# A change to a kernel

A Trainium2 kernel in raw Bass. Each change is traced through the code before it is run; then its result is given, and at the end why.

## The inputs

From the reference program:

~~~python
kernel_name = 'mk_xattn_seq_d1_seqx_r2_51e4e8'
~~~

The reference program's inputs, by name, type and shape:

~~~text
x: float32 [4, 2048, 640]
ctx_768: float32 [4, 154, 384]
L0_xattn_Wq: float32 [640, 640]
L0_xattn_Wk: float32 [384, 640]
L0_xattn_Wv: float32 [384, 640]
L0_xattn_Wq_ca: float32 [4, 640]
L0_xattn_Wk_ca: float32 [384, 640]
L0_xattn_Wv_ca: float32 [384, 640]
L0_xattn_Wout: float32 [640, 640]
L0_xattn_b_out: float32 [640]
~~~

## The kernel

This version passes the check below. Parts that the changes do not touch are left out, as marked.

~~~python
from contextlib import ExitStack
import numpy as np
import concourse.bass as bass
from concourse import mybir
F32 = mybir.dt.float32
F32R = mybir.dt.float32r
ACT = mybir.ActivationFunctionType
ALU = mybir.AluOpType
AX_X = mybir.AxisListType.X
B, S, HID = 4, 2048, 640
HEADS, DH = 8, 80
CAD, TOK, CTX = 384, 4, 154
KEYS = CTX - TOK
SCALE = float(DH) ** -0.5
P = 128
KT = HID // P
CT = CAD // P
CHUNK = 512
CHUNKS = S // CHUNK
ST = CHUNK // P
NST = S // P
VW = DH + 1
REM = KEYS - P
GRP = 4
HT = HEADS * TOK
HALF = HID // 2
BH = B * HT
ROW_OF = np.linspace(0, CAD - 1, S).astype(np.int64)
WIN0 = [int(ROW_OF[CHUNK * i]) for i in range(CHUNKS)]
WIN = max(int(ROW_OF[CHUNK * i + CHUNK - 1]) - WIN0[i] + 1 for i in range(CHUNKS))
TILE_HEADS = [[h for h in range(HEADS) if h * DH < (j + 1) * P and (h + 1) * DH > j * P] for j in range(KT)]
PAIRS = [(j, h) for j in range(KT) for h in TILE_HEADS[j]]
PAIR_AT = {jh: n for n, jh in enumerate(PAIRS)}
BANK_HEADS = [[0, 1, 2], [3, 4, 5], [6, 7]]
def score_runs():
    runs = []
    for bank, heads in enumerate(BANK_HEADS):
        for j in range(KT):
            own = [h for h in TILE_HEADS[j] if h in heads]
            if own:
                runs.append((bank, j, own[0], len(own)))
    return runs
RUNS = score_runs()
SLOTS = S // P
def turns():
    order = [("x", 0, kt) for kt in range(KT)] + [("q", 0, j) for j in range(KT)] + [("gather", 0)]
    for s in range(SLOTS):
        c, t = divmod(s, ST)
        ahead = c + 1 < CHUNKS
        if t == ST - 1 and ahead:
            order += [("q", c + 1, j) for j in range(KT)]
        order += [("p", s, part) for part in range(3)]
        if ahead:
            order += [("x", c + 1, kt) for kt in X_TURNS[t]]
        if t == 0 and c:
            order.append(("gather", c))
        order += [("o", s, 0), ("o", s, 1)]
    used, copied, use, bank = [0, 0], [0, 0], {}, 1
    for name in order:
        bank = name[2] if name[0] == "o" else 1 - bank
        use[name] = (bank, used[bank], copied[bank])
        used[bank] += 1
        copied[bank] += name[0] != "o"
    return use, used, copied
X_TURNS = [[], [0, 1], [2, 3, 4], []]
T_USE, T_USED, T_COPIED = turns()
T_HIGH = {}
for _use in T_USE:
    if _use[0] in "xq":
        T_HIGH[_use] = len(T_HIGH)
T_HIGHS = len(T_HIGH)
START = 1
G_ORDER = [("x", 0, 0), ("x", 1, 1), ("x", 2, 0), ("x", 3, 1), ("x", 4, 0)]
G_USE, G_TOTAL = {}, [0, 0]
for _name, _n, _bank in G_ORDER:
    G_USE[(_name, _n, _bank)] = G_TOTAL[_bank]
    G_TOTAL[_bank] += 1
def constants():
# ... lines 79 to 95 left out
    spread = np.tile(np.eye(TOK, dtype=np.float32), (1, 3 * HEADS))
    return {"spread": spread, "ident": ident, "head_of": head_of, "block_of": block_of, "pick": pick, "rem_of": rem_of,
            "last_row": last_row, "hi_lo": hi_lo}
class Steps:
    def __init__(self, eng, sem, rounds, per_round):
        self.eng, self.sem, self.base, self.per_round, self.n = eng, sem, rounds * per_round, per_round, 0
    def done(self, instruction):
        instruction.then_inc(self.sem, 1)
        self.n += 1
        self.eng.wait_ge(self.sem, self.base + self.n)
    def close(self):
        assert self.n == self.per_round, (self.n, self.per_round)
def cross_attention(nc, x, ctx, Wq, Wk, Wv, Wq_ca, Wk_ca, Wv_ca, Wout, b_out,
                    c_ident, c_head_of, c_block_of, c_pick, c_rem_of, c_last_row, c_hi_lo, c_spread, out):
    with ExitStack() as stack:
        def sb(name, shape, dt=F32):
            return stack.enter_context(nc.sbuf_tensor(name, shape, dt))
        def sem(name):
            return stack.enter_context(nc.semaphore(name))
# ... lines 115 to 122 left out
        wo_h, wo_l = sb("wo_h", [P, KT, HID], F32R), sb("wo_l", [P, KT, HID], F32R)
        wg_h, wg_l = sb("wg_h", [P, KT, 3 * HT], F32R), sb("wg_l", [P, KT, 3 * HT], F32R)
        m2 = sb("m2", [VW, HEADS, B, HT + 1])
        vw2_b = sb("vw2_b", [3 * HT + 2, HID], F32R)
        vw2_all = nc.dram_tensor("vw2_all", (3 * HT + 2, B, HID), F32, kind="Internal").ap()
        xc = sb("xc", [P, 2 * ST, HID])
        xt_h, xt_l = sb("xt_h", [P, KT, CHUNK], F32R), sb("xt_l", [P, KT, CHUNK], F32R)
# ... lines 130 to 138 left out
        ctx_in = hsu
        enc_t = sb("enc_t", [P, CT, KEYS])
        unit_max = sb("unit_max", [P, 2, 2 * CT])
        row_max = sb("row_max", [P, 2, CT])
        z_rec = sb("z_rec", [WIN, CHUNKS])
        z_norm = sb("z_norm", [WIN, CHUNKS, HT])
        s2 = sb("s2", [WIN, CHUNKS, HT])
        s2_max = sb("s2_max", [WIN, CHUNKS * HEADS])
        p2 = sb("p2", [WIN, CHUNKS, HT])
        p2_rep = sb("p2_rep", [WIN, CHUNKS, 3, HT])
        p2_chunk = sb("p2_chunk", [WIN, 3 * HT])
        pick = sb("pick", [WIN, CHUNK])
        p2_rows = sb("p2_rows", [3 * HT + 2, CHUNK], F32R)
        keys_h, keys_l = sb("keys_h", [P, len(PAIRS), KEYS], F32R), sb("keys_l", [P, len(PAIRS), KEYS], F32R)
        v_main = sb("v_main", [P, HEADS, VW])
        v_rem = sb("v_rem", [GRP * REM, 2, GRP, VW])
        v_tail = sb("v_tail", [REM, HID])
        qt_h, qt_l = sb("qt_h", [P, KT, CHUNK], F32R), sb("qt_l", [P, KT, CHUNK], F32R)
        g = qt_l[0:3 * HT + 1, 0:CHUNKS, :].rearrange("p j s -> p (j s)")
        o_norm = sb("o_norm", [P, HID])
        probs = sb("probs", [P, HEADS, KEYS])
        probs_rem = sb("probs_rem", [P, HEADS, REM])
        probs_t = sb("probs_t", [P, HEADS + 2, P])
        neg_max = sb("neg_max", [P, 2, HEADS])
        o_rec = sb("o_rec", [P, HEADS])
        ot_h, ot_l = sb("ot_h", [P, HID], F32R), sb("ot_l", [P, HID], F32R)
        o_tile = sb("o_tile", [P, 2, HID])
        stage_w = xc[:, 0:KT, :]
        wq_t = [xc[:, KT + j, :] for j in range(3)] + [o_norm[:, :], probs_t[:, 5:10, :].rearrange("p a b -> p (a b)")]
        v2_bd = cawork[:, 0:KT * B * 3 * HT].rearrange("p (j b n) -> p j b n", j=KT, b=B)
        vw2 = xt_h[:, :, :].rearrange("p j s -> p (j s)").rearrange("p (b n) -> p b n", b=B)
        k2_bd = probs_t[:, 0:KT, :]
        wqca_in, bias_in, ca_rows = o_tile[0:TOK, 0, :], o_tile[3 * HT:3 * HT + 2, 0, :], o_tile[0:B * TOK, 1, 0:CAD]
        bias_tmp = o_tile[3 * HT:3 * HT + 2, 1, :]
        small_t = sb("small_t", [P, CT * B * TOK + KT * TOK])
        ca_t = small_t[:, 0:CT * B * TOK].rearrange("p (k n) -> p k n", k=CT)
        wqca_t = small_t[:, CT * B * TOK:].rearrange("p (k n) -> p k n", k=KT)
        kv2_t = sb("kv2_t", [P, 2, KT, B * TOK])
        wg_full = probs[:, 0:2, :].rearrange("p a b -> p (a b)")[:, 0:KT * HT].rearrange("p (k n) -> p k n", k=KT)
        ps_t = stack.enter_context(nc.psum_tensor("ps_t", [P, 2, 512], F32))
        ps_s = stack.enter_context(nc.psum_tensor("ps_s", [P, 3, 512], F32))
        ps_w = stack.enter_context(nc.psum_tensor("ps_w", [P, 3, 512], F32))
        ps_t_flat = ps_t[:, :, :].rearrange("p a b -> p (a b)")
        ps_s_flat = ps_s[:, :, :].rearrange("p a b -> p (a b)")
        ps_w_flat = ps_w[:, :, :].rearrange("p a b -> p (a b)")
        su_in, su_wout_in, su_pe, su_dve = sem("su_in"), sem("su_wout_in"), sem("su_pe"), sem("su_dve")
        dve_setup, dve_batch, dve_head, dve_p2, dve_tile = (
            sem("dve_setup"), sem("dve_batch"), sem("dve_head"), sem("dve_p2"), sem("dve_tile"))
        kv_in, enc_full, enc_ready, kv_full, keys_ready, vals_ready, v_rem_in = (
            sem("kv_in"), sem("enc_full"), sem("enc_ready"), sem("kv_full"), sem("keys_ready"),
            sem("vals_ready"), sem("v_rem_in"))
# ... lines 190 to 205 left out
        s_full, nmax_ready, p_ready, rem_ready = sem("s_full"), sem("nmax_ready"), sem("p_ready"), sem("rem_ready")
        ov_full, on_ready, ot_high, ot_low, y_full, ya_ready, y_ready = (
            sem("ov_full"), sem("on_ready"), sem("ot_high"), sem("ot_low"), sem("y_full"),
            sem("ya_ready"), sem("y_ready"))
# ... lines 210 to 213 left out
        SETUP_LOADS = 17
        KV_LOADS = 5
        block = stack.enter_context(nc.Block())
        def bank_of(use):
            return T_USE[use][0]
        def filled(b, use):
            return b * T_USED[T_USE[use][0]] + T_USE[use][1] + 1
        def before(b, use):
            return START + b * T_COPIED[T_USE[use][0]] + T_USE[use][2]
        def copied(b, use):
            return before(b, use) + 1
        def g_turn(n, use):
            return n * G_TOTAL[use[2]] + G_USE[use]
        @block.sync
        def _(sp):
# ... lines 229 to 240 left out
            for b in range(B):
                sp.dma_start(o_tile[b * TOK:(b + 1) * TOK, 1, 0:CAD], ctx[b, KEYS:CTX, :]).then_inc(su_in, 16)
            sp.wait_ge(su_dve, 2)
            sp.dma_start(stage_w, Wout.rearrange("(k p) n -> p k n", p=P)).then_inc(su_wout_in, 16)
# ... lines 245 to 247 left out
            with sp.Fori(0, B) as b:
# ... lines 249 to 256 left out
                def load_x(i, k):
                    sp.dma_start(xc[:, k * ST:(k + 1) * ST, :],
                                 x_rows[bass.ds(b * CHUNKS + i, 1)].rearrange("a p t n -> p (a t) n")).then_inc(xc_in[k], 16)
                def load_head(h, k):
                    sp.dma_start(xh[:, k, :, 0:DH],
                                 x_heads[bass.ds(b, 1), :, :, bass.ds(h * DH, DH)].rearrange("a p s d -> p (a s) d")).then_inc(xh_in[k], 16)
                sp.wait_ge(y_ready, START + b * NST)
                load_x(0, 0)
                load_x(1, 1)
                sp.dma_start(vw2_b[:, :].bitcast(F32), vw2_all[:, bass.ds(b, 1), :].rearrange("p a n -> p (a n)")).then_inc(vw2_in, 16)
                for i in range(2, CHUNKS):
                    sp.wait_ge(gt_full[0], (b * CHUNKS + i - 1) * G_TOTAL[0])
# ... lines 269 to 283 left out
                for c in range(CHUNKS):
                    if c:
                        sp.wait_ge(t_full[bank_of(("gather", c - 1))], filled(b, ("gather", c - 1)))
                    sp.dma_start(pick[:, :], c_pick[c]).then_inc(pick_in, 16)
                    if 1 <= c < CHUNKS - 1:
# ... lines 289 to 291 left out
        def _(pe):
            def mm(out, lhs, rhs, start, stop):
                return nc.tensor.matmul(out, lhs, rhs, start=start, stop=stop, skip_group_check=True)
            def mm3(out, lhs_h, lhs_l, rhs_h, rhs_l, start, stop):
                mm(out, lhs_h, rhs_h, start, False)
                mm(out, lhs_h, rhs_l, False, False)
                return mm(out, lhs_l, rhs_h, False, stop)
            def turned(out, in_):
                k = in_.shape[0]
                return nc.tensor.transpose(out, in_, ident[0:k, 0:k])
            pe.wait_ge(su_in, 16 * SETUP_LOADS)
            def turn_wq(dst, j):
                for k in range(KT):
                    last = turned(dst[:, k * P:(k + 1) * P], stage_w[:, k, j * P:(j + 1) * P])
                return last
# ... lines 307 to 341 left out
            def turn_x(k, kt, bank, full):
                for t in range(ST):
                    last = turned(ps_t[:, bank, t * P:(t + 1) * P], xc[:, k * ST + t, kt * P:(kt + 1) * P])
                last.then_inc(full[bank], 1)
            with pe.Fori(0, B) as b:
# ... lines 347 to 365 left out
                with pe.Fori(0, CHUNKS // 2) as ip:
                    for k in range(2):
# ... lines 368 to 370 left out
                        def turn_for_g(use):
                            pe.wait_ge(gt_free[use[2]], START + g_turn(n, use))
                            turn_x(k, use[1], use[2], gt_full)
                        turn_for_g(G_ORDER[0])
                        turn_for_g(G_ORDER[1])
                        for kt in range(KT):
# ... lines 377 to 380 left out
                            last = mm3(ps_w[0:3 * HT, 0, :], wg_h[:, kt, :], wg_l[:, kt, :], xt_h[:, kt, :],
                                       xt_l[:, kt, :], kt == 0, kt == KT - 1)
                            last.then_inc(gx_used if kt < KT - 1 else g_full, 1)
                            if kt + 2 < KT:
                                turn_for_g(G_ORDER[kt + 2])
                def max_unit(h, k, u):
                    c, half = u // 2, u % 2
                    if not (isinstance(h, int) and h == 0 and u < 2):
                        pe.wait_ge(max_free, (b * HEADS + h) * 2 * CT + u - 1)
                    dst = ps_t if half else ps_s
                    for m in range(2):
                        s0 = (half * 2 + m) * 512
                        last = mm(dst[:, m, :], ca_head[0:3 * HT, k, c * P:(c + 1) * P], g[0:3 * HT, s0:s0 + 512], True, True)
                    last.then_inc(max_full, 1)
                def turn_max(h, k):
                    pe.wait_ge(rmax_ready, b * HEADS + h + 1)
                    pe.wait_ge(z_free, START + b * HEADS + (h - 1 if not isinstance(h, int) or h else 0))
                    for c in range(CT):
                        last = nc.tensor.transpose(ps_w[0:1, 2, c * P:(c + 1) * P], row_max[:, k, c:c + 1], ident[:, :])
                    last.then_inc(rmax_t, 1)
                def weights_sum(h, k):
                    pe.wait_ge(hsu_ready, START + b * HEADS + h + 1)
                    pe.wait_ge(z_free, START + b * HEADS + h)
                    for w in range(CHUNKS):
                        last = mm(ps_w[0:WIN, 2, w * (HT + 1):(w + 1) * (HT + 1)], hsu[0:VW, k, WIN0[w]:WIN0[w] + WIN],
                                  m2[:, h, b, :] if isinstance(h, int) and isinstance(b, int) else
                                  m2[:, bass.ds(h, 1), bass.ds(b, 1), :].rearrange("p a c n -> p (a c n)"), True, True)
                    last.then_inc(z_full, 1)
                def scores(h, k, st):
                    mm(ps_w[:, st % 2, 0:CAD], g[:, st * P:(st + 1) * P], ca_head[:, k, :], True, True).then_inc(sc_full, 1)
                def head(h, k, first, last_one):
                    hh = b * HEADS + h
                    pe.wait_ge(head_ready, hh + 1)
                    scores(h, k, 0)
                    scores(h, k, 1)
                    pe.wait_ge(xh_in[k], 16 * (b * (HEADS // 2) + (h // 2 if isinstance(h, int) else hp) + 1))
                    for st in range(NST):
                        pe.wait_ge(w_ready, hh * NST + st + 1)
                        if st == 0:
                            pe.wait_ge(hsu_ready, START + hh)
                        mm(ps_s[0:VW, 2, 0:CAD], xh[:, k, st, :], caw[:, st % 4, :], st == 0, st == NST - 1).then_inc(w_used, 1)
                        if st + 2 < NST:
                            scores(h, k, st + 2)
# ... lines 424 to 449 left out
                tile0, chunk0 = b * SLOTS, b * CHUNKS
                def turn_for_q(c, kts):
                    if 0 in kts:
                        pe.wait_ge(xc_in[c % 2], 16 * (b * CHUNKS + 2 + c // 2 + 1))
                    for kt in kts:
                        use = ("x", c, kt)
                        pe.wait_ge(t_free[bank_of(use)], before(b, use))
                        turn_x(c % 2, kt, bank_of(use), t_full)
                def queries(c):
                    if c:
                        pe.wait_ge(ot_low, tile0 + c * ST - 1)
                    for j in range(KT):
                        use = ("q", c, j)
                        if j == 0:
                            pe.wait_ge(t_free[bank_of(use)], before(b, use))
                            pe.wait_ge(t_free[1 - bank_of(use)], before(b, ("q", c, 1)))
                        elif j > 1:
                            pe.wait_ge(t_free[bank_of(use)], before(b, use))
                        cols = slice(j * P, (j + 1) * P)
                        for kt in range(KT):
                            last = mm3(ps_t[:, bank_of(use), :], wq_h[:, kt, cols], wq_l[:, kt, cols], xt_h[:, kt, :],
                                       xt_l[:, kt, :], kt == 0, kt == KT - 1)
                        last.then_inc(t_full[bank_of(use)], 1)
                def gather(c):
                    use = ("gather", c)
                    pe.wait_ge(pick_in, 16 * (chunk0 + c + 1))
                    pe.wait_ge(p2c_ready, chunk0 + c + 1)
                    pe.wait_ge(t_free[bank_of(use)], before(b, use))
                    mm(ps_t[0:3 * HT, bank_of(use), :], p2_chunk[:, :], pick[:, :], True, True).then_inc(t_full[bank_of(use)], 1)
                def tile_scores(s):
                    c, t = divmod(s, ST)
                    if s:
                        pe.wait_ge(p_ready, tile0 + s)
                    seen = None
                    for bank, j, h0, hs in RUNS:
                        if t == 0:
                            pe.wait_ge(t_free[bank_of(("q", c, j))], copied(b, ("q", c, j)))
                        c0 = (h0 - BANK_HEADS[bank][0]) * KEYS
                        at = PAIR_AT[(j, h0)]
                        rows = slice(t * P, (t + 1) * P)
                        last = mm3(ps_s[:, bank, c0:c0 + hs * KEYS], qt_h[:, j, rows], qt_l[:, j, rows],
                                   keys_h[:, at:at + hs, :].rearrange("p h k -> p (h k)"),
                                   keys_l[:, at:at + hs, :].rearrange("p h k -> p (h k)"), bank != seen, True)
                        seen = bank
                    last.then_inc(s_full, 1)
                def turn_weights(s):
                    if s:
                        pe.wait_ge(ot_low, tile0 + s)
                    pe.wait_ge(p_ready, tile0 + s + 1)
                    pe.wait_ge(rem_ready, tile0 + s + 1)
                    for part in range(3):
                        use = ("p", s, part)
                        bank = bank_of(use)
                        pe.wait_ge(t_free[bank], before(b, use))
                        if part < 2:
                            for q in range(GRP):
                                last = turned(ps_t[:, bank, q * P:(q + 1) * P], probs[:, GRP * part + q, 0:P])
                        else:
                            for r in range(2):
                                last = turned(ps_t[0:GRP * REM, bank, r * P:(r + 1) * P],
                                              probs_rem[:, GRP * r:GRP * (r + 1), :].rearrange("p q k -> p (q k)"))
                        last.then_inc(t_full[bank], 1)
                def values(s):
                    banks = (2, 0)
                    for r in range(2):
                        use = ("p", s, r)
                        pe.wait_ge(t_free[bank_of(use)], copied(b, use))
                        if r == 1:
                            pe.wait_ge(ya_ready, START + tile0 + s)
                        for q in range(GRP):
                            h = GRP * r + q
                            mm(ps_w[:, banks[r], q * VW:(q + 1) * VW], probs_t[:, h, :], v_main[:, h, :], q == 0, False)
                    use = ("p", s, 2)
                    pe.wait_ge(t_free[bank_of(use)], copied(b, use))
                    for r in range(2):
                        mm(ps_w[:, banks[r], 0:GRP * VW], probs_t[0:GRP * REM, HEADS + r, :],
                           v_rem[:, r, :, :].rearrange("p q v -> p (q v)"), False, True).then_inc(ov_full, 1)
                def turn_o(s):
                    pe.wait_ge(on_ready, tile0 + s + 1)
                    for bank in range(2):
                        pe.wait_ge(t_free[bank], before(b, ("o", s, bank)))
                    for j in range(KT):
                        last = turned(ps_t_flat[:, j * P:(j + 1) * P], o_norm[:, j * P:(j + 1) * P])
                        if j in (3, 4):
                            last.then_inc(t_full[j - 3], 1)
                def project(s, half):
                    c, t = divmod(s, ST)
                    if half == 0:
                        pe.wait_ge(ot_low, tile0 + s + 1)
                        if t == 0:
                            pe.wait_ge(t_free[bank_of(("gather", c))], copied(b, ("gather", c)))
                    else:
                        pe.wait_ge(y_ready, START + tile0 + s)
                    cols = slice(half * HALF, (half + 1) * HALF)
                    for kt in range(KT):
                        rows = slice(kt * P, (kt + 1) * P)
                        mm3(ps_w[:, half, 0:HALF], ot_h[:, rows], ot_l[:, rows], wo_h[:, kt, cols],
                            wo_l[:, kt, cols], kt == 0, False)
                    mm(ps_w[:, half, 0:HALF], p2_rows[:, t * P:(t + 1) * P], vw2_b[:, cols], False, True).then_inc(y_full, 1)
                turn_for_q(0, range(KT))
                queries(0)
                gather(0)
                tile_scores(0)
                pe.wait_ge(vw2_in, 16 * (b + 1))
                for s in range(SLOTS):
                    c, t = divmod(s, ST)
                    if s + 1 < SLOTS:
                        if t == ST - 1:
                            queries(c + 1)
                        tile_scores(s + 1)
                    turn_weights(s)
                    if s:
                        project(s - 1, 0)
                    if c + 1 < CHUNKS:
                        turn_for_q(c + 1, X_TURNS[t])
                    values(s)
                    if s:
                        project(s - 1, 1)
                    if t == 0 and c:
                        gather(c)
                    turn_o(s)
                project(SLOTS - 1, 0)
                project(SLOTS - 1, 1)
        @block.scalar
        def _(act):
            copy, exp = ACT.Copy, ACT.Exp
            act.wait_ge(su_dve, 6)
            act.wait_ge(vw2_out, 16)
            with act.Fori(0, B) as b:
                act.wait_ge(enc_full, b + 1)
                nc.scalar.activation(enc_t[:, :, :].rearrange("p c k -> p (c k)"), ps_t[:, 0, 0:CT * KEYS], copy).then_inc(enc_ready, 1)
                act.wait_ge(kv_full, b + 1)
                for half in range(2):
                    nc.scalar.activation(v_main[:, half * GRP:(half + 1) * GRP, 0:DH],
# ... lines 584 to 587 left out
                with act.Fori(0, CHUNKS // 2) as ip:
                    for k in range(2):
                        n = b * CHUNKS + ip * 2 + k
                        for use in G_ORDER:
# ... lines 592 to 595 left out
                            else:
                                act.wait_ge(g_full, START + n)
                            nc.scalar.activation(xt_h[:, kt, :], ps_t[:, bank, :], copy).then_inc(gx_high, 1)
                def head(h, k):
                    hh = b * HEADS + h
                    for st in range(NST):
                        act.wait_ge(sc_full, START + hh * NST + st + 1)
                        act.wait_ge(w_used, hh * NST + st + 1)
                        nc.scalar.activation(caw[:, st % 4, :], ps_w[:, st % 2, 0:CAD], exp, scale=SCALE).then_inc(w_ready, 1)
                    act.wait_ge(w_used, (hh + 1) * NST + 4)
                    nc.scalar.activation(hsu[0:VW, k, :], ps_s[0:VW, 2, 0:CAD], copy).then_inc(hsu_ready, 1)
                with act.Fori(0, HEADS // 2) as hp:
                    head(hp * 2, 0)
# ... lines 609 to 612 left out
                def high(dst, use):
                    act.wait_ge(t_full[bank_of(use)], filled(b, use))
                    nc.scalar.activation(dst, ps_t[:, bank_of(use), :], copy).then_inc(t_high, 1)
                def turned_weights(dst, src, use):
                    act.wait_ge(t_full[bank_of(use)], filled(b, use))
                    nc.scalar.activation(dst, src, copy).then_inc(t_free[bank_of(use)], 1)
                def weights(s):
                    act.wait_ge(nmax_ready, tile0 + s + 1)
                    for h in range(HEADS):
                        bank, c = h // 3, h % 3
                        last = nc.scalar.activation(probs[:, h, :], ps_s[:, bank, c * KEYS:(c + 1) * KEYS], exp,
                                                    bias=neg_max[:, s % 2, h:h + 1], scale=SCALE)
                    last.then_inc(p_ready, 1)
                def store(s):
                    act.wait_ge(y_ready, START + tile0 + s + 1)
                    act.dma_start(out_rows[bass.ds(tile0 + s, 1)].rearrange("a p n -> p (a n)"),
                                  o_tile[:, s % 2, :]).then_inc(stored[s % 2], 16)
# ... lines 630 to 634 left out
                for s in range(SLOTS):
                    c, t = divmod(s, ST)
                    if t == ST - 1 and c + 1 < CHUNKS:
                        for j in range(KT):
                            high(qt_h[:, j, :], ("q", c + 1, j))
                    use = ("p", s, 0)
                    turned_weights(probs_t[:, 0:GRP, :], ps_t[:, bank_of(use), :].rearrange("p (r s) -> p r s", r=GRP), use)
                    use = ("p", s, 2)
                    turned_weights(probs_t[0:GRP * REM, HEADS:HEADS + 2, :],
                                   ps_t[0:GRP * REM, bank_of(use), 0:2 * P].rearrange("p (r s) -> p r s", r=2), use)
                    if s + 1 < SLOTS:
                        weights(s + 1)
                    if s > 1:
                        store(s - 2)
                    if c + 1 < CHUNKS:
                        for kt in X_TURNS[t]:
                            high(xt_h[:, kt, :], ("x", c + 1, kt))
                    for bank in range(2):
                        act.wait_ge(t_full[bank], filled(b, ("o", s, bank)))
                    nc.scalar.activation(ot_h[:, :], ps_t_flat[:, 0:HID], copy).then_inc(ot_high, 1)
                store(SLOTS - 2)
                store(SLOTS - 1)
            for k in range(2):
                act.wait_ge(stored[k], START + 16 * B * SLOTS // 2)
        @block.vector
        def _(dve):
            v = nc.vector
            dve.wait_ge(su_in, 16 * SETUP_LOADS)
            steps = Steps(dve, dve_setup, 0, 0)
            for started in (s2_ready, y_ready, ya_ready, z_free, hsu_ready, g_ready, g_full, sc_full, *gt_free, *t_free, *stored):
                dve.sem_inc(started, START)
            dve.sem_inc(gx_used, KT - 1)
            dve.sem_inc(w_used, 4)
            v.memset(p2_rows[3 * HT:3 * HT + 2, :].bitcast(F32), 1.0)
            v.memset(v_main[:, :, DH:VW], 1.0)
            v.memset(m2[:, :, :, :], 0.0)
            steps.done(v.memset(v_rem[:, :, :, :], 0.0))
            v.tensor_copy(m2[:, :, :, HT:HT + 1], last_row[:, :].unsqueeze(1).unsqueeze(1).broadcast_to([VW, HEADS, B, 1]))
            for r in range(2):
                v.tensor_copy(v_rem[:, r, :, DH], rem_of[:, :])
            steps.done(v.tensor_copy(wq_h[:, :, :], stage_w))
            v.tensor_tensor(wq_l[:, :, :], stage_w, wq_h[:, :, :], ALU.subtract)
            dve.wait_ge(su_pe, 1)
            for j, src in enumerate((ps_t_flat, ps_s_flat, ps_w_flat)):
                v.tensor_copy(wq_t[j], src[:, 0:HID])
            n = CT * B * TOK + KT * TOK
            steps.done(v.tensor_copy(small_t[:, :], ps_s[:, 2, 0:n]))
            wg_src = wqca_t.unsqueeze(2).broadcast_to([P, KT, HEADS, TOK])
            wg_mask = head_of[:, :, :].unsqueeze(3).broadcast_to([P, KT, HEADS, TOK])
            steps.done(v.tensor_tensor(wg_full.rearrange("p k (h t) -> p k h t", h=HEADS), wg_src, wg_mask, ALU.mult))
            for r in range(3):
                last = v.tensor_copy(wg_h[:, :, r * HT:(r + 1) * HT], wg_full)
            steps.done(last)
            for r in range(3):
                last = v.tensor_tensor(wg_l[:, :, r * HT:(r + 1) * HT], wg_full, wg_h[:, :, 0:HT], ALU.subtract)
            last.then_inc(su_dve, 1)
            dve.wait_ge(su_pe, 2)
            v.tensor_copy(wq_t[3], ps_t_flat[:, 0:HID])
            v.tensor_copy(wq_t[4], ps_s_flat[:, 0:HID])
# ... lines 694 to 728 left out
            last.then_inc(su_dve, 1)
            def low_x(b, n, k, order, turn, high, free):
                for use in order[0:KT]:
                    _, kt, bank = use
                    dve.wait_ge(high, n * KT + kt + 1)
                    v.tensor_tensor(xt_l[:, kt, :], ps_t[:, bank, :], xt_h[:, kt, :], ALU.subtract).then_inc(free[bank], 1)
            with dve.Fori(0, B) as b:
                dve.wait_ge(kv_full, b + 1)
# ... lines 737 to 747 left out
                low = slice(HT, 2 * HT)
                v.tensor_tensor(ca_all[low, :], ps_w[low, 2, 0:CAD], ca_all[low, :], ALU.subtract).then_inc(keys_ready, 1)
                with dve.Fori(0, CHUNKS // 2) as ip:
                    for k in range(2):
# ... lines 752 to 755 left out
                        at = bass.ds(i * CHUNK, CHUNK)
                        v.tensor_copy(g[0:3 * HT, at], ps_w[0:3 * HT, 0, :]).then_inc(g_high, 1)
                        dve.wait_ge(g_high, n + 1)
                        low = slice(2 * HT, 3 * HT)
                        v.tensor_tensor(g[low, at], ps_w[low, 0, :], g[low, at], ALU.subtract).then_inc(g_ready, 1)
                def set_head(h, k):
                    v.tensor_scalar(ca_head[0:3 * HT, k, :], ca_all[:, :],
                                    block_of[:, bass.ds(h, 1)] if not isinstance(h, int) else block_of[:, h:h + 1],
                                    None, ALU.mult).then_inc(head_set, 1)
                def maxima(h, k):
                    first = (b * HEADS + h) * 2 * CT
                    for u in range(2 * CT):
                        dve.wait_ge(max_full, first + u + 1)
                        src = ps_t if u % 2 else ps_s
                        v.tensor_reduce(unit_max[:, k, u:u + 1], src[:, 0:2, :], mybir.AxisListType.XY, ALU.max).then_inc(max_free, 1)
                    dve.wait_ge(max_free, first + 2 * CT)
                    v.tensor_reduce(row_max[:, k, :], unit_max[:, k, :].rearrange("p (c a) -> p c a", a=2), AX_X, ALU.max).then_inc(rmax_ready, 1)
                    dve.wait_ge(rmax_t, b * HEADS + h + 1)
                    v.tensor_scalar(ca_head[3 * HT:3 * HT + 1, k, :], ps_w[0:1, 2, 0:CAD], -1.0, None, ALU.mult).then_inc(head_ready, 1)
                def add_head(h):
                    hh = b * HEADS + h
# ... lines 777 to 787 left out
                def head(h, k, first):
                    dve.wait_ge(sc_full, START + (b * HEADS + h) * NST)
                    set_head(h + 1, 1 - k)
                    if not first:
                        add_head(h - 1)
                    maxima(h + 1, 1 - k)
# ... lines 794 to 807 left out
                steps.done(v.tensor_reduce(s2_max[:, :], by_head(s2), AX_X, ALU.max))
                v.tensor_tensor(by_head(s2), by_head(s2), spread_t, ALU.subtract).then_inc(s2_ready, 1)
                dve.wait_ge(e2_ready, b + 1)
                steps.done(v.tensor_reduce(s2_max[:, :], by_head(p2), AX_X, ALU.add))
# ... lines 812 to 816 left out
                steps.close()
                tile0 = b * SLOTS
                steps = Steps(dve, dve_tile, b, CHUNKS + 3 * SLOTS)
                dve.wait_ge(p2_ready, b + 1)
                def low(dst, high_part, use):
                    dve.wait_ge(t_high, b * T_HIGHS + T_HIGH[use] + 1)
                    v.tensor_tensor(dst, ps_t[:, bank_of(use), :], high_part, ALU.subtract).then_inc(t_free[bank_of(use)], 1)
                def pick_window(c):
                    v.tensor_copy(p2_chunk[:, :], p2_rep[:, c, :, :].rearrange("p r n -> p (r n)")).then_inc(p2c_ready, 1)
                def picked(c):
                    use = ("gather", c)
                    dve.wait_ge(t_full[bank_of(use)], filled(b, use))
                    steps.done(v.tensor_copy(p2_rows[0:3 * HT, :], ps_t[0:3 * HT, bank_of(use), :]))
                    low_rows = slice(2 * HT, 3 * HT)
                    v.tensor_tensor(p2_rows[low_rows, :], ps_t[low_rows, bank_of(use), :], p2_rows[low_rows, :],
                                    ALU.subtract).then_inc(t_free[bank_of(use)], 1)
                def maximum(s):
                    dve.wait_ge(s_full, tile0 + s + 1)
                    v.tensor_reduce(neg_max[:, s % 2, 0:6].rearrange("p (a h) -> p a h", a=2),
                                    ps_s[:, 0:2, 0:3 * KEYS].rearrange("p a (h k) -> p a h k", h=3), AX_X, ALU.max)
                    steps.done(v.tensor_reduce(neg_max[:, s % 2, 6:8], ps_s[:, 2, 0:2 * KEYS].rearrange("p (h k) -> p h k", h=2),
                                               AX_X, ALU.max))
                    v.tensor_scalar(neg_max[:, s % 2, :], neg_max[:, s % 2, :], -SCALE, None, ALU.mult).then_inc(nmax_ready, 1)
                def remaining(s):
                    dve.wait_ge(p_ready, tile0 + s + 1)
                    v.tensor_copy(probs_rem[:, :, :], probs[:, :, P:KEYS]).then_inc(rem_ready, 1)
                def turned_weights(s):
                    use = ("p", s, 1)
                    dve.wait_ge(t_full[bank_of(use)], filled(b, use))
                    v.tensor_copy(probs_t[:, GRP:HEADS, :],
                                  ps_t[:, bank_of(use), :].rearrange("p (r s) -> p r s", r=GRP)).then_inc(t_free[bank_of(use)], 1)
                def normalise(s):
                    for r in range(2):
                        dve.wait_ge(ov_full, (tile0 + s) * 2 + r + 1)
                        o = ps_w[:, 2 if r == 0 else 0, 0:GRP * VW].rearrange("p (q v) -> p q v", q=GRP)
                        steps.done(v.reciprocal(o_rec[:, r * GRP:(r + 1) * GRP], o[:, :, DH]))
                        last = v.tensor_tensor(o_norm[:, r * HALF:(r + 1) * HALF].rearrange("p (q d) -> p q d", q=GRP),
                                               o[:, :, 0:DH],
                                               o_rec[:, r * GRP:(r + 1) * GRP].unsqueeze(2).broadcast_to([P, GRP, DH]), ALU.mult)
                    last.then_inc(on_ready, 1)
                def add_rows(s, half):
                    c, t = divmod(s, ST)
                    if half == 0:
                        dve.wait_ge(stored[s % 2], START + 16 * (b * (SLOTS // 2) + s // 2))
                    dve.wait_ge(y_full, (tile0 + s) * 2 + half + 1)
                    cols = slice(half * HALF, (half + 1) * HALF)
                    v.tensor_tensor(o_tile[:, s % 2, cols], ps_w[:, half, 0:HALF], xc[:, c % 2 * ST + t, cols],
                                    ALU.add).then_inc((ya_ready, y_ready)[half], 1)
                pick_window(0)
                for kt in range(KT):
# ... lines 867 to 871 left out
                for s in range(SLOTS):
                    c, t = divmod(s, ST)
                    remaining(s)
                    if t == ST - 1 and c + 1 < CHUNKS:
                        for j in range(KT):
                            low(qt_l[:, j, :], qt_h[:, j, :], ("q", c + 1, j))
                    if s + 1 < SLOTS:
                        maximum(s + 1)
                    turned_weights(s)
                    if s:
                        add_rows(s - 1, 0)
                    if c + 1 < CHUNKS:
                        for kt in X_TURNS[t]:
                            low(xt_l[:, kt, :], xt_h[:, kt, :], ("x", c + 1, kt))
                    if t == 0 and c:
                        pick_window(c)
                    normalise(s)
                    if s:
                        add_rows(s - 1, 1)
                    if t == 0 and c:
                        picked(c)
                    dve.wait_ge(ot_high, tile0 + s + 1)
                    v.tensor_tensor(ot_l[:, :], ps_t_flat[:, 0:HID], ot_h[:, :], ALU.subtract).then_inc(ot_low, 1)
                add_rows(SLOTS - 1, 0)
                add_rows(SLOTS - 1, 1)
                steps.close()
_INS = ["x", "ctx_768", "L0_xattn_Wq", "L0_xattn_Wk", "L0_xattn_Wv", "L0_xattn_Wq_ca", "L0_xattn_Wk_ca",
        "L0_xattn_Wv_ca", "L0_xattn_Wout", "L0_xattn_b_out"]
_CONSTS = ["ident", "head_of", "block_of", "pick", "rem_of", "last_row", "hi_lo", "spread"]
def kernel(**inputs):
    import concourse.bacc as _bacc
    from concourse.bass_utils import run_bass_kernel_spmd as _run
    nc = _bacc.Bacc("TRN2", target_bir_lowering=False, num_devices=1)
    consts = constants()
    arrays, args = {}, []
    for name, a in [(n, inputs[n]) for n in _INS] + [(n, consts[n]) for n in _CONSTS]:
        a = np.ascontiguousarray(a)
        arrays[f"in_{name}_dram"] = a
        args.append(nc.dram_tensor(f"in_{name}_dram", a.shape, mybir.dt.from_np(a.dtype), kind="ExternalInput").ap())
    out = nc.dram_tensor("out_dram", (B, S, HID), F32, kind="ExternalOutput").ap()
# ... lines 912 to 915 left out
~~~

## The check

Each version is built for the chip and then run in the instruction-level simulator with its race detector on. The run must end, and the outputs must be finite and agree with the reference within bounds. A version can fail by a data race, a semaphore race, a deadlock, NaN or inf, wrong values, a read of memory that it has not written, or a refusal by the build. The simulator fills memory that was never written with NaN and refuses most reads of bytes that still belong to an earlier tile.

## Change 1, to the kernel above

~~~diff
--- before.py
+++ after.py
@@ -51,9 +51,9 @@
             order += [("q", c + 1, j) for j in range(KT)]
         order += [("p", s, part) for part in range(3)]
         if ahead:
-            order += [("x", c + 1, kt) for kt in X_TURNS[t]]
-        if t == 0 and c:
-            order.append(("gather", c))
+            order += [("x", c + 1, kt) for kt in X_EARLY[t] + X_LATE[t]]
+            if t == GATHER_AT:
+                order.append(("gather", c + 1))
         order += [("o", s, 0), ("o", s, 1)]
     used, copied, use, bank = [0, 0], [0, 0], {}, 1
     for name in order:
@@ -62,7 +62,9 @@
         used[bank] += 1
         copied[bank] += name[0] != "o"
     return use, used, copied
-X_TURNS = [[], [0, 1], [2, 3, 4], []]
+X_EARLY = [[], [0, 1], [2, 3], []]
+X_LATE = [[], [], [4], []]
+GATHER_AT = 1
 T_USE, T_USED, T_COPIED = turns()
 T_HIGH = {}
 for _use in T_USE:
@@ -148,7 +150,7 @@
         p2_rep = sb("p2_rep", [WIN, CHUNKS, 3, HT])
         p2_chunk = sb("p2_chunk", [WIN, 3 * HT])
         pick = sb("pick", [WIN, CHUNK])
-        p2_rows = sb("p2_rows", [3 * HT + 2, CHUNK], F32R)
+        p2_rows = sb("p2_rows", [3 * HT + 2, 2, CHUNK], F32R)
         keys_h, keys_l = sb("keys_h", [P, len(PAIRS), KEYS], F32R), sb("keys_l", [P, len(PAIRS), KEYS], F32R)
         v_main = sb("v_main", [P, HEADS, VW])
         v_rem = sb("v_rem", [GRP * REM, 2, GRP, VW])
@@ -161,7 +163,7 @@
         probs_t = sb("probs_t", [P, HEADS + 2, P])
         neg_max = sb("neg_max", [P, 2, HEADS])
         o_rec = sb("o_rec", [P, HEADS])
-        ot_h, ot_l = sb("ot_h", [P, HID], F32R), sb("ot_l", [P, HID], F32R)
+        ot_h, ot_l = sb("ot_h", [P, 2, HID], F32R), sb("ot_l", [P, 2, HID], F32R)
         o_tile = sb("o_tile", [P, 2, HID])
         stage_w = xc[:, 0:KT, :]
         wq_t = [xc[:, KT + j, :] for j in range(3)] + [o_norm[:, :], probs_t[:, 5:10, :].rearrange("p a b -> p (a b)")]
@@ -170,11 +172,13 @@
         k2_bd = probs_t[:, 0:KT, :]
         wqca_in, bias_in, ca_rows = o_tile[0:TOK, 0, :], o_tile[3 * HT:3 * HT + 2, 0, :], o_tile[0:B * TOK, 1, 0:CAD]
         bias_tmp = o_tile[3 * HT:3 * HT + 2, 1, :]
-        small_t = sb("small_t", [P, CT * B * TOK + KT * TOK])
+        probs_flat = probs[:, :, :].rearrange("p a b -> p (a b)")
+        small_n, kv2_n = CT * B * TOK + KT * TOK, 2 * KT * B * TOK
+        small_t = probs_flat[:, 0:small_n]
         ca_t = small_t[:, 0:CT * B * TOK].rearrange("p (k n) -> p k n", k=CT)
         wqca_t = small_t[:, CT * B * TOK:].rearrange("p (k n) -> p k n", k=KT)
-        kv2_t = sb("kv2_t", [P, 2, KT, B * TOK])
-        wg_full = probs[:, 0:2, :].rearrange("p a b -> p (a b)")[:, 0:KT * HT].rearrange("p (k n) -> p k n", k=KT)
+        kv2_t = probs_flat[:, small_n:small_n + kv2_n].rearrange("p (a j n) -> p a j n", a=2, j=KT)
+        wg_full = probs_flat[:, small_n + kv2_n:small_n + kv2_n + KT * HT].rearrange("p (k n) -> p k n", k=KT)
         ps_t = stack.enter_context(nc.psum_tensor("ps_t", [P, 2, 512], F32))
         ps_s = stack.enter_context(nc.psum_tensor("ps_s", [P, 3, 512], F32))
         ps_w = stack.enter_context(nc.psum_tensor("ps_w", [P, 3, 512], F32))
@@ -492,12 +496,14 @@
                                    keys_l[:, at:at + hs, :].rearrange("p h k -> p (h k)"), bank != seen, True)
                         seen = bank
                     last.then_inc(s_full, 1)
-                def turn_weights(s):
-                    if s:
-                        pe.wait_ge(ot_low, tile0 + s)
-                    pe.wait_ge(p_ready, tile0 + s + 1)
-                    pe.wait_ge(rem_ready, tile0 + s + 1)
-                    for part in range(3):
+                def turn_weights(s, parts):
+                    if parts[0] == 0:
+                        if s:
+                            pe.wait_ge(ot_low, tile0 + s)
+                        pe.wait_ge(p_ready, tile0 + s + 1)
+                    else:
+                        pe.wait_ge(rem_ready, tile0 + s + 1)
+                    for part in parts:
                         use = ("p", s, part)
                         bank = bank_of(use)
                         pe.wait_ge(t_free[bank], before(b, use))
@@ -532,20 +538,24 @@
                         last = turned(ps_t_flat[:, j * P:(j + 1) * P], o_norm[:, j * P:(j + 1) * P])
                         if j in (3, 4):
                             last.then_inc(t_full[j - 3], 1)
-                def project(s, half):
+                def project(s, half, kts=range(KT)):
                     c, t = divmod(s, ST)
-                    if half == 0:
+                    if kts[0]:
+                        pass
+                    elif half == 0:
                         pe.wait_ge(ot_low, tile0 + s + 1)
                         if t == 0:
                             pe.wait_ge(t_free[bank_of(("gather", c))], copied(b, ("gather", c)))
                     else:
                         pe.wait_ge(y_ready, START + tile0 + s)
                     cols = slice(half * HALF, (half + 1) * HALF)
-                    for kt in range(KT):
+                    for kt in kts:
                         rows = slice(kt * P, (kt + 1) * P)
-                        mm3(ps_w[:, half, 0:HALF], ot_h[:, rows], ot_l[:, rows], wo_h[:, kt, cols],
+                        mm3(ps_w[:, half, 0:HALF], ot_h[:, s % 2, rows], ot_l[:, s % 2, rows], wo_h[:, kt, cols],
                             wo_l[:, kt, cols], kt == 0, False)
-                    mm(ps_w[:, half, 0:HALF], p2_rows[:, t * P:(t + 1) * P], vw2_b[:, cols], False, True).then_inc(y_full, 1)
+                    if kts[-1] == KT - 1:
+                        mm(ps_w[:, half, 0:HALF], p2_rows[:, c % 2, t * P:(t + 1) * P], vw2_b[:, cols], False,
+                           True).then_inc(y_full, 1)
                 turn_for_q(0, range(KT))
                 queries(0)
                 gather(0)
@@ -557,17 +567,22 @@
                         if t == ST - 1:
                             queries(c + 1)
                         tile_scores(s + 1)
-                    turn_weights(s)
+                    turn_weights(s, (0, 1))
                     if s:
                         project(s - 1, 0)
+                    turn_weights(s, (2,))
                     if c + 1 < CHUNKS:
-                        turn_for_q(c + 1, X_TURNS[t])
+                        turn_for_q(c + 1, X_EARLY[t])
                     values(s)
+                    if c + 1 < CHUNKS:
+                        turn_for_q(c + 1, X_LATE[t])
+                        if t == GATHER_AT:
+                            gather(c + 1)
                     if s:
-                        project(s - 1, 1)
-                    if t == 0 and c:
-                        gather(c)
+                        project(s - 1, 1, range(0, 2))
                     turn_o(s)
+                    if s:
+                        project(s - 1, 1, range(2, KT))
                 project(SLOTS - 1, 0)
                 project(SLOTS - 1, 1)
         @block.scalar
@@ -647,11 +662,11 @@
                     if s > 1:
                         store(s - 2)
                     if c + 1 < CHUNKS:
-                        for kt in X_TURNS[t]:
+                        for kt in X_EARLY[t] + X_LATE[t]:
                             high(xt_h[:, kt, :], ("x", c + 1, kt))
                     for bank in range(2):
                         act.wait_ge(t_full[bank], filled(b, ("o", s, bank)))
-                    nc.scalar.activation(ot_h[:, :], ps_t_flat[:, 0:HID], copy).then_inc(ot_high, 1)
+                    nc.scalar.activation(ot_h[:, s % 2, :], ps_t_flat[:, 0:HID], copy).then_inc(ot_high, 1)
                 store(SLOTS - 2)
                 store(SLOTS - 1)
             for k in range(2):
@@ -665,7 +680,7 @@
                 dve.sem_inc(started, START)
             dve.sem_inc(gx_used, KT - 1)
             dve.sem_inc(w_used, 4)
-            v.memset(p2_rows[3 * HT:3 * HT + 2, :].bitcast(F32), 1.0)
+            v.memset(p2_rows[3 * HT:3 * HT + 2, :, :].bitcast(F32), 1.0)
             v.memset(v_main[:, :, DH:VW], 1.0)
             v.memset(m2[:, :, :, :], 0.0)
             steps.done(v.memset(v_rem[:, :, :, :], 0.0))
@@ -678,7 +693,7 @@
             for j, src in enumerate((ps_t_flat, ps_s_flat, ps_w_flat)):
                 v.tensor_copy(wq_t[j], src[:, 0:HID])
             n = CT * B * TOK + KT * TOK
-            steps.done(v.tensor_copy(small_t[:, :], ps_s[:, 2, 0:n]))
+            steps.done(v.tensor_copy(small_t, ps_s[:, 2, 0:n]))
             wg_src = wqca_t.unsqueeze(2).broadcast_to([P, KT, HEADS, TOK])
             wg_mask = head_of[:, :, :].unsqueeze(3).broadcast_to([P, KT, HEADS, TOK])
             steps.done(v.tensor_tensor(wg_full.rearrange("p k (h t) -> p k h t", h=HEADS), wg_src, wg_mask, ALU.mult))
@@ -826,9 +841,9 @@
                 def picked(c):
                     use = ("gather", c)
                     dve.wait_ge(t_full[bank_of(use)], filled(b, use))
-                    steps.done(v.tensor_copy(p2_rows[0:3 * HT, :], ps_t[0:3 * HT, bank_of(use), :]))
+                    steps.done(v.tensor_copy(p2_rows[0:3 * HT, c % 2, :], ps_t[0:3 * HT, bank_of(use), :]))
                     low_rows = slice(2 * HT, 3 * HT)
-                    v.tensor_tensor(p2_rows[low_rows, :], ps_t[low_rows, bank_of(use), :], p2_rows[low_rows, :],
+                    v.tensor_tensor(p2_rows[low_rows, c % 2, :], ps_t[low_rows, bank_of(use), :], p2_rows[low_rows, c % 2, :],
                                     ALU.subtract).then_inc(t_free[bank_of(use)], 1)
                 def maximum(s):
                     dve.wait_ge(s_full, tile0 + s + 1)
@@ -881,17 +896,20 @@
                     if s:
                         add_rows(s - 1, 0)
                     if c + 1 < CHUNKS:
-                        for kt in X_TURNS[t]:
+                        for kt in X_EARLY[t]:
                             low(xt_l[:, kt, :], xt_h[:, kt, :], ("x", c + 1, kt))
-                    if t == 0 and c:
-                        pick_window(c)
+                        if t == GATHER_AT:
+                            pick_window(c + 1)
                     normalise(s)
+                    if c + 1 < CHUNKS:
+                        for kt in X_LATE[t]:
+                            low(xt_l[:, kt, :], xt_h[:, kt, :], ("x", c + 1, kt))
+                        if t == GATHER_AT:
+                            picked(c + 1)
+                    dve.wait_ge(ot_high, tile0 + s + 1)
+                    v.tensor_tensor(ot_l[:, s % 2, :], ps_t_flat[:, 0:HID], ot_h[:, s % 2, :], ALU.subtract).then_inc(ot_low, 1)
                     if s:
                         add_rows(s - 1, 1)
-                    if t == 0 and c:
-                        picked(c)
-                    dve.wait_ge(ot_high, tile0 + s + 1)
-                    v.tensor_tensor(ot_l[:, :], ps_t_flat[:, 0:HID], ot_h[:, :], ALU.subtract).then_inc(ot_low, 1)
                 add_rows(SLOTS - 1, 0)
                 add_rows(SLOTS - 1, 1)
                 steps.close()
~~~

### Trace

1. Hunks in order.
 - `turns()` now lists `X_EARLY[t] + X_LATE[t]`, then `gather(c+1)` at t==1, which moves `T_USE` entries of ps_t banks 0/1.
 - New constants replace `X_TURNS`.
 - `p2_rows` becomes [98, 2, 512], indexed c%2. `ot_h`/`ot_l` become [P, 2, 640], indexed s%2.
 - `small_t` and `kv2_t` become views of `probs`, and `wg_full` moves to a later range of it.
 - `turn_weights` is split into (0,1) and (2,), with `rem_ready` waited only before part 2.
 - `project` takes `kts`.
 - PE loop: p0/p1, project half 0, p2, early x, values, late x, gather, project half 1 kt 0-1, turn_o, kt 2-4.
 - ACT follows the new x lists and the ot_h slot.
 - DVE: `pick_window(c+1)` before normalise; late x low and `picked(c+1)` after it; the ot_l subtract now precedes `add_rows(s-1, 1)`.

2. Does PE order equal `turns()` order? At s=1 (c=0,t=1): p0,p1,p2, x(1,0), x(1,1), gather(1), o. PE issues the same, with non-ps_t work between. At s=2: p0..p2, x2, x3, values, x4, o. At s=3: q(1,0..4), p, o. At s=13 there is no chunk ahead: p, o. Prologue gather(0) plus gathers 1..3 gives four per batch, as before. The table and the code agree.

3. ps_t bank reuse. Every fill waits `before(b, use)`, so all earlier non-o fills of that bank are freed; t_free grows one use at a time, whether ACT or DVE adds. "o" fills are not counted. The next fill after one is p(s+1), guarded by `ot_low, tile0 + s`, or q(c+1), guarded by `ot_low, tile0 + c * ST - 1`: for s=3 that is tile0+3, so o(2) is consumed. x and gather always follow p. No bank conflict.

4. `T_HIGH` numbering follows x(c+1,0..4), then q(c+1,0..4). ACT issues 0,1 at t=1, 2,3,4 at t=2, q at t=3. DVE waits by number, and its low for x4 comes after normalise. Closed.

5. Can late x or gather deadlock with normalise? At s=2 PE's values needs copied p0, p1, p2 (ACT, DVE, ACT) and `ya_ready` from `add_rows(1, 0)`; DVE reaches that before early lows. Early x needs ACT highs, which sit after `weights(3)` and `store(0)`. store(0) needs y_ready for tile 0, made at the end of DVE iteration 1 from `project(0,1)` kt 2-4, already issued by PE. `weights(3)` needs maximum(3), before the p1 copy in DVE. Then values, normalise, x4 and turn_o proceed. At s=1 normalise precedes `picked(1)`, and PE's values precedes gather(1). No cycle.

6. The pick load: does `gather(c+1)` three tiles earlier starve? SP loads pick c after gather(c-1) is full. Pick 1 follows gather(0). Pick 2 follows gather(1) at s=1. Lines 289-291 are left out, so whatever wait they place before pick 2 is unseen. x(2,0) must be transposed at s=5 before gather(2) anyway, and any chunk load there that waits for tile 3 is met by `add_rows(3,1)` at s=4; likewise tile 7 at s=8 for s=9. `pick` itself is overwritten only after the gather's t_full.

7. `p2_chunk`: `pick_window(c+1)` overwrites it after `picked(c)` waited for gather(c)'s t_full. picked(0)'s place in the prologue is left out; gather(0) needs it before p0 can use the bank chain. p2c_ready rises once per chunk, matching `chunk0 + c + 1`.

8. p2_rows slot: `picked(2)` at s=5 writes slot 0. Its last reader is project(3,1), whose stop matmul raises y_full; DVE waits for that in `add_rows(3,1)` at the end of s=4. `picked(1)` at s=1 in a later batch overwrites slot 1 after the preceding batch's final add_rows. A single slot would have broken here, since chunk c is still in use; two slots hold. The ones rows 96-97 are memset in both slots, and start at partition 96. Project reads `c % 2` of its own tile.

9. ot slots: ACT writes slot s%2 after turn_o(s) raises t_full. Readers of that slot are project(s-2), ending with kt 2-4 in PE iteration s-1. The Trainium skill says matmuls complete in program order, so those reads are over. ot_l follows ot_high. Project(s-1,1) kt 2-4 runs while slot s%2 is written: the opposite slot. Closed.

10. The split accumulation group in ps_w bank 1: kt==0 starts, turn_o writes only ps_t, kt 2-4 and the p2_rows matmul add without start. `first_mm` clears only its own bank, so ps_t transposes leave the bits of bank 1. No other writer of bank 1 intervenes: values uses banks 2 and 0. The `kts[0]` test skips waits only in the second piece; the first waited y_ready START+tile0+s-1, meaning tile s-2 is read. y_full is raised only by `kts[-1] == KT - 1`, twice per tile, matching (tile0+s)*2+half+1.

11. ps_w banks 0/2: project(s-1,0) starts after ot_low s, behind normalise(s-1); values r=1 waits ya_ready for add_rows(s-1,0). Bank 2 is guarded by the ot_low wait retained in parts (0,1).

12. Does dropping rem_ready before p0/p1 expose probs? ACT's `weights(s+1)` comes after its p2 copy, whose t_full means PE completed p0, p1 and p2, and PE waited rem_ready before p2. So both readers of probs are finished. probs_rem is rewritten only after p_ready of s+1, later than p2.

13. The DVE swap: at s=15, ot_l, then add_rows(14,1). The tail then runs project(15,0) and project(15,1), the latter waiting y_ready START+tile0+15, met. `stored` for add_rows(s-1,0) needs store(s-3), issued in ACT iteration s-1. Steps count stays 4+3·16=52.

14. Setup views: 68 + 160 + 160 = 388 of 1200 probs floats, disjoint. wg_full reads small_t from a different range. The visible first main-loop write of probs is `weights`, after ACT's `su_dve` 6 and `vw2_out` waits and a whole batch prologue. The setup readers in lines 694-728 and PE's 307-341 are left out; B-wide m2 and v2_bd show kv2_t feeding setup products.

15. Space: p2_rows +2048, ot +5120, freed 272+640, net +6256 bytes per partition. Lines 115-122 and 130-138 hide allocations, so no total can be formed. Operands stay float32r with unit inner step.

16. Weighing: no fault is found in the printed lines. The riskiest new access is picked(c+1) writing p2_rows while chunk c runs, closed by the second slot and `dve.wait_ge(y_full, ...)` in add_rows. The remaining doubt is space and hidden setup lines. The forecast is a pass.

Verdict before the run: it passes the check (chance of passing: 88 in 100).

### Result

The version passed the check.

## Why change 1 passed

A near version failed with a data race:

~~~text
RaceCondition: Single-core race (core 0)
WRITE(ot_h) without proper synchronization with prior op READ(ot_h) which is PE instruction #967, but this WRITE is only synchronized with PE instructions through #965.
Prior Instruction I-1849 :  PE Matmult out=[dt.float32@ps_w_set+512:[[1536, 128], [1, 320]]] in=[dt.float32r@wo_l_set+1600:[[3200, 128], [1, 320]], dt.float32r@ot_h_set+256:[[640, 128], [1, 128]]] start_tensor_calc=False stop_tensor_calc=False tile_size=(128, 128) tile_position=(0, 0) 
[cut]
~~~

From that version to this one (the hunks that bear on the fault; 2 others are left out):

~~~diff
--- before.py
+++ after.py
@@ -164,5 +164,5 @@
         neg_max = sb("neg_max", [P, 2, HEADS])
         o_rec = sb("o_rec", [P, HEADS])
-        ot_h, ot_l = sb("ot_h", [P, HID], F32R), sb("ot_l", [P, HID], F32R)
+        ot_h, ot_l = sb("ot_h", [P, 2, HID], F32R), sb("ot_l", [P, 2, HID], F32R)
         o_tile = sb("o_tile", [P, 2, HID])
         stage_w = xc[:, 0:KT, :]
@@ -550,5 +552,5 @@
                     for kt in kts:
                         rows = slice(kt * P, (kt + 1) * P)
-                        mm3(ps_w[:, half, 0:HALF], ot_h[:, rows], ot_l[:, rows], wo_h[:, kt, cols],
+                        mm3(ps_w[:, half, 0:HALF], ot_h[:, s % 2, rows], ot_l[:, s % 2, rows], wo_h[:, kt, cols],
                             wo_l[:, kt, cols], kt == 0, False)
                     if kts[-1] == KT - 1:
@@ -665,5 +667,5 @@
                     for bank in range(2):
                         act.wait_ge(t_full[bank], filled(b, ("o", s, bank)))
-                    nc.scalar.activation(ot_h[:, :], ps_t_flat[:, 0:HID], copy).then_inc(ot_high, 1)
+                    nc.scalar.activation(ot_h[:, s % 2, :], ps_t_flat[:, 0:HID], copy).then_inc(ot_high, 1)
                 store(SLOTS - 2)
                 store(SLOTS - 1)
@@ -906,5 +908,5 @@
                             picked(c + 1)
                     dve.wait_ge(ot_high, tile0 + s + 1)
-                    v.tensor_tensor(ot_l[:, :], ps_t_flat[:, 0:HID], ot_h[:, :], ALU.subtract).then_inc(ot_low, 1)
+                    v.tensor_tensor(ot_l[:, s % 2, :], ps_t_flat[:, 0:HID], ot_h[:, s % 2, :], ALU.subtract).then_inc(ot_low, 1)
                     if s:
                         add_rows(s - 1, 1)
~~~

The change splits the second projection: `project(s - 1, 1, range(2, KT))` is now issued after `turn_o(s)`. ACT needs only `t_full` from `turn_o(s)` before it writes `ot_h`, so that wait says nothing about matmuls issued later.

The near version kept one `ot_h`. Its message names the read: `wo_l_set+1600` is 2·640+320 and `ot_h_set+256` is 2·128. With output at `ps_w_set+512`, that is kt 2 of half 1, the second matmul of `mm3`. The write was ordered only through #965, likely the last transpose of `turn_o(s)`; the read is #967.

Here ACT writes `ot_h[:, s % 2, :]` while the late matmuls read slot (s-1) % 2. The slot being written was last read by `project(s-2, 1, range(2, KT))`, issued before `turn_o(s)`. Matmuls complete in program order (the Trainium skill, TensorE), so the `t_full` wait covers those reads. `ot_l` follows through `ot_high`; no run with a single `ot_l` and two `ot_h` slots is shown.

The original kernel needed one slot because all of `project(s - 1, 1)` stood before `turn_o(s)`. The deciding rule comes from the code's order and waits, and the message shows the checker applying it.

On a chip. No chip run of this version is shown, and a pass in the simulator leaves that open.

The trace in hindsight. Step 9 decided it: it names the late kt 2-4 reads and the opposite slot. Step 16 ranked `p2_rows` as the riskiest access, while the near version's run broke at `ot_h`.

Step 3 is false in "x and gather always follow p": `turn_for_q(0, range(KT))` and `gather(0)` run before the first p of each batch. Its "next fill" cases therefore leave out what follows o(15); the result shows no race there.

Step 7 names the wrong fill in "before p0 can use the bank chain": `turns()` gives `gather(0)` bank 0 and p0 of tile 0 bank 1, so p1 is the first fill whose `t_free` wait needs `picked(0)`.

Steps 6, 7, 14 and 15 rested partly on left-out lines. The pass settles, for the checker, the doubts about the pick load, the setup views and space.

To carry over. When part of a matmul group is moved past the instruction whose semaphore releases its operand's next writer, check that the writer waits for the moved reads too, or that it uses another slot whose last reads were issued before that semaphore's increment.
